# A change to a kernel

A Trainium2 kernel in raw Bass for eight cores. Each change is traced through the code before it is run; then its result is given, and at the end why.

## The inputs

From the reference program:

~~~python
kernel_name = 'mk_macaron_d1_jaxref_1024_c74e7c'
~~~

The reference program's inputs, by name, type and shape, before any split over the cores:

~~~text
L0_attn_x: float32 [8, 4096, 1024]
L0_attn_w: float32 [1024]
L0_attn_u: float32 [1024]
L0_attn_mix_k: float32 [1024]
L0_attn_mix_v: float32 [1024]
L0_attn_mix_r: float32 [1024]
L0_attn_Wk: float32 [1024, 1024]
L0_attn_Wv: float32 [1024, 1024]
L0_attn_Wr: float32 [1024, 1024]
L0_attn_Wo: float32 [1024, 1024]
L0_ffn_w_gate: float32 [4096, 1024]
L0_ffn_w_up: float32 [4096, 1024]
L0_ffn_w_down: float32 [1024, 4096]
~~~

## The kernel

This version passes the check below. Parts that the changes do not touch are left out, as marked.

~~~python
import contextlib
import numpy as np
import concourse.bass as bass
import concourse.mybir as mybir
from concourse.bass_utils import run_bass_kernel_spmd
F32 = mybir.dt.float32
BF16 = mybir.dt.bfloat16
F16 = mybir.dt.float16
F8 = mybir.dt.float8e4
ALU = mybir.AluOpType
ACT = mybir.ActivationFunctionType
AXX = mybir.AxisListType.X
P = 128
NEG = -1.0e30
RMAGIC = 12582912.0
HMAGIC = 1536.0
def _flat(t):
    return int(np.prod(t.shape[1:]))
def ap2(t, off, n, pcnt=P):
    return bass.AP(t, off, [[_flat(t), pcnt], [1, n]])
def ap3(t, off, d1, s1, d2, s2=1, pcnt=P):
    return bass.AP(t, off, [[_flat(t), pcnt], [s1, d1], [s2, d2]])
class Sig:
    def __init__(self, nc, ctx, name, table):
        self.sem = ctx.enter_context(nc.semaphore(name))
        self.n = 0
        self.whole = name in table
        self.at = table.setdefault(name, {})
    def tick(self, key=None, by=1):
        self.n += by
        if key is not None:
            self.at[key] = self.n
        return self.sem
    def val(self, key):
        return self.at[key] if self.whole else self.at.get(key, 1)
def build_pass(table, T, C, II):
    NCT = C // P
    TT = 512
    NSUB = TT // P
    NT = T // TT
    IW = 512
    NIW = II // IW
    NIC = II // P
    NST = NIW * NSUB
    ND = 8
    NJ = NIC // ND
    NW = 11
    NW0 = 5
    NFIRST = 3
    UB = 4096
    XW = TT + 16
    KD = 4
    NSLOT = NCT + 2
    SUM_BANK = (0, 1, 6)
    SLOT_FIRST = {0: 0, 1: 2, 2: 5, 3: 8, 4: 11, 5: 14, 6: 17, 7: 20, 8: 23, 9: 26}
    SLOT_LATER = {4: 0, 5: 5, 6: 10, 7: 15, 8: 20, 9: 24}
    nc = bass.Bass("TRN2", target_bir_lowering=False, dynamic_dma_scratch_size=1024)
    x_in = nc.dram_tensor("x", [T, C], F32, kind="ExternalInput").ap()
    out = nc.dram_tensor("out", [T, C], F32, kind="ExternalOutput").ap()
    wf_in = nc.dram_tensor("Wffn", [24, P, UB], F32, kind="ExternalInput").ap()
    wa_in = nc.dram_tensor("Watt", [16, P, UB // 2], F32, kind="ExternalInput").ap()
    prm_d = nc.dram_tensor("prm", [P, 5 * NCT], F32, kind="ExternalInput").ap()
    scr_f = nc.dram_tensor("scr_f", [24, P, UB], F8, kind="Internal").ap()
    scr_a = nc.dram_tensor("scr_a", [16, P, UB // 2], BF16, kind="Internal").ap()
    scr_x1 = nc.dram_tensor("scr_x1", [T, C], F32, kind="Internal").ap()
    scr_x2 = nc.dram_tensor("scr_x2", [T, C], F32, kind="Internal").ap()
    ctx = contextlib.ExitStack()
    with ctx:
        def sbt(name, shape, dt=F32):
            return ctx.enter_context(nc.sbuf_tensor(name, shape, dt))
        def sig(name):
            return Sig(nc, ctx, name, table)
        dv = sig("dve_done")
        ac = sig("act_done")
        pe = sig("pe_done")
        po = sig("pool_done")
        prm_in = sig("params_landed")
# ... lines 78 to 80 left out
        at_st = [sig(f"attn_chunk_stored{i}") for i in range(2)]
        w_in = [sig(f"unit_landed{i}") for i in range(NW)]
        x_ld = sig("x_landed")
        x_st = sig("x_stored")
# ... lines 85 to 87 left out
        psA = ctx.enter_context(nc.psum_tensor("psA", [P, 8, 512], F32))
        def psum(bank, n, pcnt=P):
            return ap2(psA, bank * 512, n, pcnt)
        prm = sbt("prm_sb", [P, 5 * NCT])
        wneg = sbt("wneg", [P, NCT])
# ... lines 93 to 114 left out
        dsc = [sbt(f"dsc{f}", [P, NSUB]) for f in range(2)]
        hm = sbt("hm", [P, NSUB, NIW // 2 + 1])
        ha = sbt("ha", [P, NSUB])
        wkd = sbt("wkd", [P, 1])
        prepd = sbt("prepd", [P, 1])
        hs = sbt("hs", [P, NSUB])
        xs = sbt("xs", [P, NSUB, C])
        xqT = sbt("xqT", [P, NCT, TT], F16)
        sctx = contextlib.ExitStack()
        def sb0(name, shape, dt=F32):
            return sctx.enter_context(nc.sbuf_tensor(name, shape, dt))
        atf = [sb0(f"atf{i}", [P, UB // 2]) for i in range(2)]
        atb = [sb0(f"atb{i}", [P, UB // 2], BF16) for i in range(2)]
        sctx.close()
        sctx = contextlib.ExitStack()
        atw = sb0("atw", [P, UB])
        junk = sb0("junk", [P, UB], F16)
        sctx.close()
        kvr_sb = [sbt(nm, [P, NCT, TT], F16) for nm in ("k_sb", "v_sb", "sr_sb")]
        k_sb, v_sb, sr_sb = kvr_sb
        sctx = contextlib.ExitStack()
        ring = [sb0(f"ring{i}", [P, UB // 2], BF16) for i in range(NW0)]
        gate = [sb0(f"gate{i}", [P, IW]) for i in range(4)]
        lctx = contextlib.ExitStack()
        cen0 = [lctx.enter_context(nc.sbuf_tensor(f"cen0{i}", [P, C], F32)) for i in range(NSUB)]
        xq0 = [lctx.enter_context(nc.sbuf_tensor(f"xq0{i}", [P, C], F16)) for i in range(NSUB)]
        lctx.close()
        hbuf = sb0("hbuf", [P, NSUB, II], F16)
        wctx = contextlib.ExitStack()
        def sb1(name, shape, dt=F32):
            return wctx.enter_context(nc.sbuf_tensor(name, shape, dt))
        wch = [ap2(sb1(f"wch{i}", [P, UB]), 0, UB) for i in range(6)] + [ap2(atw, 0, UB), ap2(xs, 0, UB)]
        qf = sb1("qf", [P, UB], F16)
        q8 = [sb1(f"q8{i}", [P, UB], F8) for i in range(2)]
        wctx.close()
        ring += [sb0(f"ring{i}", [P, UB // 2], BF16) for i in range(NW0, NW)]
        ring8 = [r.bitcast(F8) for r in ring]
        hqT = sb0("hqT", [P, NIC, TT], F16)
        xnT = sb0("xnT", [P, NCT, XW], BF16)
        lrp = [sb0(f"lrp{i}", [P, NCT, TT], BF16) for i in range(2)]
        rwk = lrp[1]
        wctx = contextlib.ExitStack()
        ob = sb1("ob", [P, TT + 1])
        pb = sb1("pb", [P, TT + 1])
        qb = sb1("qb", [P, TT + 1])
        bv = sb1("bv", [P, TT])
        eb = [sb1(f"eb{i}", [P, 3, TT]) for i in range(2)]
        dn = [sb1(f"dn{i}", [P, TT]) for i in range(2)]
        nm = [sb1(f"nm{i}", [P, TT]) for i in range(2)]
        wctx.close()
        wctx = contextlib.ExitStack()
        cen = [sb1(f"cen{i}", [P, C]) for i in range(NSUB)]
        xq = [sb1(f"xq{i}", [P, C], F16) for i in range(NSUB)]
        xn = [sb1(f"xn{i}", [P, C], BF16) for i in range(NSUB)]
        wctx.close()
        sctx.close()
        units = []
        for r in range(NT + 1):
            if r < NT:
                units += [("gu0", r, k) for k in range(2 * NIW)]
            if r >= 1:
                units += [("wo", r - 1, k) for k in range(4)]
            if r < NT:
                units += [("dn0", r, k) for k in range(ND)]
            if r >= 1:
                units += [("gu1", r - 1, k) for k in range(2 * NIW)]
            if r < NT:
                units += [("kvr", r, k) for k in range(12)]
            if r >= 1:
                units += [("dn1", r - 1, k) for k in range(ND)]
        unit_no = {u: n for n, u in enumerate(units)}
        N0 = 2 * NIW
        def slot(n):
            return n % NW0 if n < N0 else (5, 6, 7, 8, 9, 10, 1, 2, 3, 4, 0)[(n - N0) % NW]
        def before(n):
            if n < N0:
                return n - NW0
            return N0 - NW0 + n - N0 - (NW - NW0) if n < N0 + NW else n - NW
        def unit_src(ph, k):
            if ph in ("gu0", "gu1"):
                return scr_f[(k % 2) * 8 + k // 2, :, :]
            if ph in ("dn0", "dn1"):
                return scr_f[16 + k, :, :]
            if ph == "kvr":
                return scr_a[k, :, :]
            return scr_a[12 + k, :, :]
        def x_rows(t, i):
            return bass.AP(t.tensor, i * TT * C, [[C, P], [P * C, NSUB], [1, C]])
        def sync_prog(e):
            e.dma_start(prm[:], prm_d[:, :]).then_inc(prm_in.tick("all", 16), 16)
            e.dma_start(xs[:], x_rows(x_in, 0)).then_inc(x_ld.tick(("lnx", 0), 16), 16)
            def chunk(m):
                e.dma_start(wch[m % 8], wf_in[m, :, :]).then_inc(ch_in[m % 8].tick(m, 16), 16)
            def ternary_store(m):
                e.wait_ge(dv.sem, dv.val(("tern", m)))
                e.dma_start(scr_f[m, :, :], q8[m % 2][:]).then_inc(q8_st[m % 2].tick(m, 16), 16)
            def turn_xq(f, t, src=xq):
                for sub in range(NSUB):
                    e.wait_ge(dv.sem, dv.val(("xq", f, t, sub)))
                    e.dma_start_transpose(ap3(xqT, sub * P, NCT, TT, P), src[sub][:]
                                          ).then_inc(xqT_in[sub].tick((f, t), 16), 16)
            def turn_xn(t):
                for sub in range(NSUB):
                    e.wait_ge(dv.sem, dv.val(("xn", t, sub)))
                    e.dma_start_transpose(ap3(xnT, 16 + sub * P, NCT, XW, P), xn[sub][:]
                                          ).then_inc(xnT_in[sub].tick(t, 16), 16)
            def turn_hq(f, t, sub):
                e.wait_ge(dv.sem, dv.val(("hq", f, t, sub)))
                e.dma_start_transpose(ap3(hqT, sub * P, NIC, TT, P), ap2(hbuf, sub * II, II)
                                      ).then_inc(hqT_in[sub].tick((f, t), 16), 16)
            def after(ph, t, k):
                if ph in ("gu0", "gu1"):
                    f = int(ph == "gu1")
                    if k == 2 * NIW - 3:
                        turn_hq(f, t, 0)
                    if k == 2 * NIW - 2:
                        turn_hq(f, t, 1)
                    if k == 2 * NIW - 1:
                        turn_hq(f, t, 2)
                        turn_hq(f, t, 3)
                if ph == "dn0" and t >= 1 and k == 4:
                    turn_xq(1, t - 1)
                if ph == "wo" and t == NT - 1 and k == 3:
                    turn_xq(1, t)
                if ph == "gu0" and t == 0 and k == 15:
                    e.dma_start(xs[:], x_rows(x_in, 0)).then_inc(x_ld.tick(("d1", 0), 16), 16)
                if ph == "dn0" and t == 0 and k == ND - 1:
                    turn_xn(0)
                if ph == "gu1" and t + 1 < NT and k == 3:
                    turn_xn(t + 1)
                if ph == "kvr" and t + 1 < NT and k == 11:
                    turn_xq(0, t + 1)
                if ph == "gu0" and k == 1 and t >= 2:
                    e.wait_ge(dv.sem, dv.val(("dev", 1, t - 2, NSUB - 1)))
                    e.dma_start(x_rows(out, t - 2), xs[:]).then_inc(x_st.tick(("out", t - 2), 16), 16)
                if ph == "gu0" and k == 6 and t >= 1:
                    if t >= 2:
                        e.wait_ge(x_st.sem, x_st.val(("out", t - 2)))
                    else:
                        e.wait_ge(dv.sem, dv.val(("xread", 0, t)))
                    e.dma_start(xs[:], x_rows(scr_x1, t - 1)).then_inc(x_ld.tick(("wo", t - 1), 16), 16)
                if ph == "dn0" and k == 1 and t >= 1:
                    e.wait_ge(dv.sem, dv.val(("x2", t - 1, NSUB - 1)))
                    e.dma_start(x_rows(scr_x2, t - 1), xs[:]).then_inc(x_st.tick(("x2", t - 1), 16), 16)
                if ph == "dn0" and k == 5 and t >= 1:
                    e.wait_ge(dv.sem, dv.val(("xread", 1, t - 1)))
                    e.wait_ge(x_st.sem, x_st.val(("x2", t - 1)))
                    e.dma_start(xs[:], x_rows(x_in, t)).then_inc(x_ld.tick(("d1", t), 16), 16)
                r = t + 1 if ph == "gu1" else t
                if r < NT and ((ph == "gu1" and k == 1) or (ph == "kvr" and r == 0 and k == 0)):
                    e.wait_ge(dv.sem, dv.val(("dev", 0, r, NSUB - 1)))
                    e.dma_start(x_rows(scr_x1, r), xs[:]).then_inc(x_st.tick(("x1", r), 16), 16)
                if r + 1 < NT and ((ph == "gu1" and k == 10) or (ph == "kvr" and r == 0 and k == 3)):
                    e.wait_ge(dv.sem, dv.val(("xn", r, NSUB - 1)))
                    e.wait_ge(x_st.sem, x_st.val(("x1", r)))
                    e.dma_start(xs[:], x_rows(x_in, r + 1)).then_inc(x_ld.tick(("lnx", r + 1), 16), 16)
                if ph == "dn1" and t < NT - 1 and k == 1:
                    if t + 2 < NT:
                        e.wait_ge(dv.sem, dv.val(("xread", 0, t + 2)))
                    else:
                        e.wait_ge(dv.sem, dv.val(("xn", t + 1, NSUB - 1)))
                        e.wait_ge(x_st.sem, x_st.val(("x1", t + 1)))
                    e.wait_ge(x_st.sem, x_st.val(("x2", t)))
                    e.dma_start(xs[:], x_rows(scr_x2, t)).then_inc(x_ld.tick(("d2", t), 16), 16)
                if ph == "dn1" and t == NT - 2 and k == ND - 1:
                    e.wait_ge(dv.sem, dv.val(("dev", 1, t, NSUB - 1)))
                    e.dma_start(x_rows(out, t), xs[:]).then_inc(x_st.tick(("out", t), 16), 16)
                    e.wait_ge(x_st.sem, x_st.val(("out", t)))
                    e.dma_start(xs[:], x_rows(scr_x1, t + 1)).then_inc(x_ld.tick(("wo", t + 1), 16), 16)
            used_up = [0]
            def unit_load(n):
                ph, t, k = units[n]
                if before(n) >= 0:
                    e.wait_ge(pe.sem, pe.val(("unit", before(n))))
                    while used_up[0] <= before(n):
                        used_up[0] += 1
                        after(*units[used_up[0] - 1])
                if t == 0 and ph in ("gu0", "dn0"):
                    m = (k % 2) * 8 + k // 2 if ph == "gu0" else 16 + k
                    e.wait_ge(q8_st[m % 2].sem, q8_st[m % 2].val(m))
                if ph in ("kvr", "wo") and t == 0:
                    a = k + (12 if ph == "wo" else 0)
                    e.wait_ge(at_st[a % 2].sem, at_st[a % 2].val(a))
                dst = ring[slot(n)] if ph in ("kvr", "wo") else ring8[slot(n)]
                e.dma_start(dst[:], unit_src(ph, k)).then_inc(w_in[slot(n)].tick(n, 16), 16)
            for m in range(7):
                chunk(m)
            e.wait_ge(dv.sem, dv.val(("xread", 0, 0)))
            chunk(7)
            for m in range(16):
                if m < 8:
                    e.wait_ge(dv.sem, dv.val(("t1", m)))
                    chunk(m + 8)
                ternary_store(m)
                if m == 0:
                    turn_xq(0, 0, xq0)
                if 9 <= m <= 11:
                    unit_load(2 * (m - 9))
                    if m < 11:
                        unit_load(2 * (m - 9) + 1)
            for n in range(NW0, N0):
                unit_load(n)
                if n >= 11:
                    ternary_store(n + 5)
            for m in range(21, 24):
                ternary_store(m)
            e.wait_ge(dv.sem, dv.val("prep"))
            for n in range(N0, len(units)):
                unit_load(n)
            for n in range(len(units) - NW, len(units)):
                e.wait_ge(pe.sem, pe.val(("unit", n)))
                after(*units[n])
            e.wait_ge(dv.sem, dv.val(("dev", 1, NT - 1, NSUB - 1)))
            e.dma_start(x_rows(out, NT - 1), xs[:]).then_inc(x_st.tick(("out", NT - 1), 16), 16)
            e.wait_ge(x_st.sem, x_st.val(("out", NT - 1)))
        def gpsimd_prog(e):
            def own():
                e.wait_ge(po.sem, po.n)
            e.memset(mhalf[:], -0.5).then_inc(po.tick(), 1)
            def root(key):
                e.wait_ge(dv.sem, dv.val(("var", key)))
                var = ap3(mv, 1, NSUB, 2, 1)
                e.tensor_scalar(ve[:], var, 1.0e-5, None, ALU.add).then_inc(po.tick(), 1)
                own()
                e.tensor_tensor(ry[:], ve[:], mhalf[:], ALU.pow).then_inc(po.tick(), 1)
                own()
                e.tensor_tensor(rt[:], ry[:], ry[:], ALU.mult).then_inc(po.tick(), 1)
                own()
                e.tensor_tensor(rt[:], rt[:], ve[:], ALU.mult).then_inc(po.tick(), 1)
                own()
                e.tensor_scalar(rt[:], rt[:], -0.5, 1.5, ALU.mult, ALU.add).then_inc(po.tick(), 1)
                own()
                e.tensor_tensor(rstd[:], ry[:], rt[:], ALU.mult).then_inc(po.tick(("rstd", key)), 1)
            def cast(a):
                e.wait_ge(at_in[a % 2].sem, at_in[a % 2].val(a))
                if a >= 2:
                    e.wait_ge(at_st[a % 2].sem, at_st[a % 2].val(a - 2))
                e.tensor_copy(atb[a % 2][:], atf[a % 2][:]).then_inc(po.tick(("cast", a)), 1)
# ... lines 353 to 362 left out
        def scalar_prog(e):
            def own():
                e.wait_ge(ac.sem, ac.n)
            e.wait_ge(prm_in.sem, prm_in.val("all"))
            e.activation(wneg[:], ap2(prm, 0, NCT), ACT.Exp).then_inc(ac.tick("wexp"), 1)
            def abs_sum(m):
                e.wait_ge(ch_in[m % 8].sem, ch_in[m % 8].val(m))
                own()
                e.activation(junk[:], wch[m % 8], ACT.Abs, accum_out=red[:, m:m + 1]
                             ).then_inc(ac.tick(("abs", m)), 1)
            def scaled(m):
                if m % 8 == 0:
                    e.wait_ge(dv.sem, dv.val(("winv", m // 8)))
                if m % 2 and m < 16:
                    e.wait_ge(dv.sem, dv.val(("abs", m)))
                own()
                e.activation(wch[m % 8], wch[m % 8], ACT.Identity, bias=magic[:],
                             scale=winv[:, m // 8:m // 8 + 1]).then_inc(ac.tick(("scaled", m)), 1)
            for nb in range(0, 8, 2):
                abs_sum(nb)
            for m in range(8):
                scaled(m)
                if m in (2, 4, 6):
                    abs_sum(m + 6)
            abs_sum(14)
            def down_chunk(m):
                e.wait_ge(dv.sem, dv.val(("t1", m - 8)))
                e.dma_start(wch[m % 8], wf_in[m, :, :]).then_inc(ch_in[m % 8].tick(m, 16), 16)
            for m in range(8, 11):
                scaled(m)
            down_chunk(16)
            def prep_side(n):
                if n < 7:
                    down_chunk(17 + n)
                if n < 5:
                    scaled(11 + n)
                elif n < 19 and (n - 5) % 2 == 0:
                    abs_sum(16 + (n - 5) // 2)
                elif n == 18:
                    abs_sum(23)
                elif 20 <= n < 28:
                    scaled(16 + n - 20)
            def cast_load(a):
                if a >= 2:
                    e.wait_ge(po.sem, po.val(("cast", a - 2)))
                e.dma_start(atf[a % 2][:], wa_in[a, :, :]).then_inc(at_in[a % 2].tick(a, 16), 16)
            def cast_store(a):
                e.wait_ge(po.sem, po.val(("cast", a)))
                e.dma_start(scr_a[a, :, :], atb[a % 2][:]).then_inc(at_st[a % 2].tick(a, 16), 16)
            gate_free = [0] * 4
            def wkv_slot(t, i):
                if i < NCT:
                    b = i % 2
                    e.wait_ge(dv.sem, dv.val(("A", t, i)))
                    e.activation(ap2(eb[b], 0, 2 * TT), ap2(eb[b], 0, 2 * TT), ACT.Exp
                                 ).then_inc(ac.tick(), 1)
                if 1 <= i <= NCT:
                    b = (i - 1) % 2
                    e.wait_ge(dv.sem, dv.val(("B", t, i - 1)))
                    e.activation(dn[b][:], dn[b][:], ACT.Ln, bias=ones[:, 0:1]).then_inc(ac.tick(), 1)
                    own()
                    e.activation(dn[b][:], dn[b][:], ACT.Exp, scale=-1.0
                                 ).then_inc(ac.tick(("rec", t, i - 1)), 1)
                if i < NCT:
                    b = i % 2
                    e.activation(ap2(eb[b], 2 * TT, TT), ap2(eb[b], 2 * TT, TT), ACT.Sigmoid
                                 ).then_inc(ac.tick(("ex", t, i)), 1)
            def gu(f, t, side=None):
                for n in range(NST):
                    iw, sub = n // NSUB, n % NSUB
                    e.wait_ge(pe.sem, pe.val(("g", f, t, n)))
                    if gate_free[n % 4]:
                        e.wait_ge(dv.sem, gate_free[n % 4])
                    e.activation(gate[n % 4][:], psum(2 * (n % 4), IW), ACT.Silu,
                                 scale=gsc[f][:, sub:sub + 1]).then_inc(ac.tick(("gate", f, t, n)), 1)
                    gate_free[n % 4] = dv.val(("h", f, t, n))
                    if side is not None:
                        side(n)
            for r in range(NT + 1):
                s0 = KD if r >= 2 else 0
                starts = SLOT_LATER if r >= 2 else SLOT_FIRST
                def wkv_side(n):
                    for i in range(s0, NCT + 1):
                        if starts[i + 1] == n:
                            wkv_slot(r - 1, i)
                if r < NT:
                    gu(0, r, wkv_side if r >= 1 else prep_side)
                else:
                    for i in range(s0, NCT + 1):
                        wkv_slot(r - 1, i)
                if r >= 1:
                    gu(1, r - 1)
                if r == 0:
                    cast_load(0)
                    cast_load(1)
                    for a in range(16):
                        cast_store(a)
                        if a + 2 < 16:
                            cast_load(a + 2)
                    for i in range(2):
                        e.wait_ge(at_st[i].sem, at_st[i].val(14 + i))
                if r < NT:
                    for m in range(3):
                        for dch in range(NCT):
                            e.wait_ge(pe.sem, pe.val(("kvr", r, m, dch)))
                            e.activation(ap2(kvr_sb[m], dch * TT, TT), psum((m * NCT + dch) % 8, TT),
                                         ACT.Sigmoid if m == 2 else ACT.Copy
                                         ).then_inc(ac.tick(("kvr", r, m, dch)), 1)
                if 1 <= r < NT:
                    for i in range(KD):
                        wkv_slot(r, i)
        def vector_prog(e):
            def own():
                e.wait_ge(dv.sem, dv.n)
            e.memset(ones[:], 1.0).then_inc(dv.tick("ones"), 1)
            e.memset(magic[:], RMAGIC).then_inc(dv.tick(), 1)
            e.memset(stO[:], NEG).then_inc(dv.tick(), 1)
            e.memset(stP[:], 0.0).then_inc(dv.tick(), 1)
            e.memset(stQ[:], 0.0).then_inc(dv.tick(), 1)
            e.wait_ge(ac.sem, ac.val("wexp"))
            e.tensor_scalar(wneg[:], wneg[:], -1.0, None, ALU.mult).then_inc(dv.tick(), 1)
            def abs_sum(m):
                e.wait_ge(ch_in[m % 8].sem, ch_in[m % 8].val(m))
                e.tensor_reduce(red[:, m:m + 1], wch[m % 8], AXX, ALU.add,
                                apply_absolute_value=True).then_inc(dv.tick(("abs", m)), 1)
            def weight_mean(oi):
                e.wait_ge(ac.sem, ac.val(("abs", 8 * oi + (7 if oi == 2 else 6))))
                own()
                e.tensor_reduce(acc[:, oi:oi + 1], red[:, 8 * oi:8 * oi + 8], AXX, ALU.add
                                ).then_inc(dv.tick(("acc", oi)), 1)
                e.wait_ge(pe.sem, pe.val(("sum", oi)))
                e.tensor_scalar(wmean[:, oi:oi + 1], psum(SUM_BANK[oi], 1), 1.0 / (C * II), 1.0e-5,
                                ALU.mult, ALU.max).then_inc(dv.tick(("summed", oi)), 1)
                own()
                e.reciprocal(winv[:, oi:oi + 1], wmean[:, oi:oi + 1]).then_inc(dv.tick(("winv", oi)), 1)
                if oi < 2:
                    e.tensor_scalar(wk127[:, oi:oi + 1], wmean[:, oi:oi + 1], 1.0 / 127.0, None,
                                    ALU.mult).then_inc(dv.tick(), 1)
                else:
                    e.tensor_scalar(wkd[:], wmean[:, 2:3], 0.5, None, ALU.mult).then_inc(dv.tick(), 1)
            def ternary(m):
                b = m % 2
                own()
                e.wait_ge(ac.sem, ac.val(("scaled", m)))
                e.tensor_scalar(qf[:], wch[m % 8], RMAGIC, 1.0, ALU.subtract, ALU.min
                                ).then_inc(dv.tick(("t1", m)), 1)
                own()
                if m >= 2:
                    e.wait_ge(q8_st[b].sem, q8_st[b].val(m - 2))
                e.tensor_scalar(q8[b][:], qf[:], -1.0, None, ALU.max, saturate=False
                                ).then_inc(dv.tick(("tern", m)), 1)
            def prep_rest():
                for m in range(10, 16):
                    ternary(m)
                    yield
                for _ in range(12):
                    yield
                weight_mean(2)
                yield
                for m in range(16, 24):
                    ternary(m)
                    yield
                for i in range(2):
                    e.wait_ge(q8_st[i].sem, q8_st[i].val(22 + i))
                e.memset(prepd[:], 0.0).then_inc(dv.tick("prep"), 1)
            def stats(key):
                for sub in range(NSUB):
                    for j in range(2):
                        e.bn_stats(st6[:, sub, 6 * j:6 * j + 6], ap2(xs, sub * C + 512 * j, 512)
                                   ).then_inc(dv.tick(), 1)
                    yield
                own()
                for sub in range(NSUB):
                    e.bn_aggr(mv[:, sub, :], ap3(st6, sub * 12, 2, 6, 6)
                              ).then_inc(dv.tick(("var", key)), 1)
                yield
            def ln_quant(f, t, cen=cen, xq=xq):
                for _ in stats(("q", f, t)):
                    pass
                own()
                for sub in range(NSUB):
                    e.tensor_scalar(cen[sub][:], ap2(xs, sub * C, C), mv[:, sub, 0:1], None,
                                    ALU.subtract).then_inc(dv.tick(("xread", f, t)), 1)
                own()
                for sub in range(NSUB):
                    e.tensor_reduce(amax[:, sub:sub + 1], cen[sub][:], AXX, ALU.max,
                                    apply_absolute_value=True).then_inc(dv.tick(), 1)
                own()
                e.wait_ge(po.sem, po.val(("rstd", ("q", f, t))))
                e.tensor_tensor(amax[:], amax[:], rstd[:], ALU.mult).then_inc(dv.tick(), 1)
# ... lines 553 to 587 left out
            def ln_attn(t):
                r_now[0] = t
                own()
                if t:
                    e.tensor_copy(ap3(xnT, 15, NCT, XW, 1), ap3(xnT, 15 + TT, NCT, XW, 1)
                                  ).then_inc(dv.tick(), 1)
                else:
                    e.memset(ap3(xnT, 15, NCT, XW, 1), 0.0).then_inc(dv.tick(), 1)
                yield from stats(("n", t))
# ... lines 597 to 657 left out
            def wkv_C(t, ct):
                b = ct % 2
                own()
                e.wait_ge(ac.sem, ac.val(("rec", t, ct)))
                e.tensor_tensor(nm[b][:], nm[b][:], dn[b][:], ALU.mult).then_inc(dv.tick(), 1)
                own()
                e.tensor_tensor(ap2(rwk, ct * TT, TT), nm[b][:], ap2(sr_sb, ct * TT, TT), ALU.mult
                                ).then_inc(dv.tick(("rwk", t)), 1)
                yield
            def wkv_begin(t):
                e.wait_ge(ac.sem, ac.val(("kvr", t, 2, NCT - 1)))
                if t + 1 < NT:
                    for sub in range(NSUB):
                        e.wait_ge(xqT_in[sub].sem, xqT_in[sub].val((0, t + 1)))
                own()
            def wkv_slot(t, i):
                if i == 0:
                    wkv_begin(t)
                if i < NCT:
                    yield from wkv_A(t, i)
                if 1 <= i <= NCT:
                    yield from wkv_B(t, i - 1)
                if i >= 2:
                    yield from wkv_C(t, i - 2)
            def wkv(t, i0, i1):
                for i in range(i0, i1):
                    yield from wkv_slot(t, i)
            def wkv_paced(t, starts, pace):
                step = 0
                for i, at in starts.items():
                    while step < at:
                        yield
                        step += 1
                    k = 0
                    for _ in wkv_slot(t, i):
                        k += 1
                        if k % pace == 0:
                            yield
                            step += 1
# ... lines 697 to 712 left out
            def gu(f, t, bg, pace):
                for n in range(NST):
                    iw, sub = n // NSUB, n % NSUB
                    if iw == 0 and turned_before:
                        e.wait_ge(hqT_in[sub].sem, hqT_in[sub].val(turned_before[-1]))
                    e.wait_ge(pe.sem, pe.val(("u", f, t, n)))
                    e.wait_ge(ac.sem, ac.val(("gate", f, t, n)))
                    e.scalar_tensor_tensor(ap2(hbuf, sub * II + iw * IW, IW), psum(2 * (n % 4) + 1, IW),
                                           usc[f][:, sub:sub + 1], gate[n % 4][:], ALU.mult, ALU.mult
                                           ).then_inc(dv.tick(("h", f, t, n)), 1)
                    if iw % 2 and iw < NIW - 1:
                        own()
                        e.tensor_reduce(hm[:, sub, iw // 2:iw // 2 + 1],
                                        ap2(hbuf, sub * II + (iw - 1) * IW, 2 * IW), AXX, ALU.max,
                                        apply_absolute_value=True).then_inc(dv.tick(), 1)
                    if iw >= NIW - 2:
                        own()
                        c = NIW // 2 - 1 + iw - (NIW - 2)
                        e.tensor_reduce(hm[:, sub, c:c + 1], ap2(hbuf, sub * II + iw * IW, IW), AXX,
                                        ALU.max, apply_absolute_value=True).then_inc(dv.tick(), 1)
                    if iw == NIW - 1:
                        quant_h(f, t, sub)
                    for _ in range(pace):
                        next(bg, None)
                turned_before.append((f, t))
                for _ in bg:
                    pass
            turned_before = []
            def down_out(f, t):
                for sub in range(NSUB):
                    e.wait_ge(pe.sem, pe.val(("dn", f, t, sub)))
                    e.scalar_tensor_tensor(ap2(xs, sub * C, C), psum(2 * sub, C), dsc[f][:, sub:sub + 1],
                                           ap2(xs, sub * C, C), ALU.mult, ALU.add
                                           ).then_inc(dv.tick(("dev", f, t, sub)), 1)
            e.wait_ge(x_ld.sem, x_ld.val(("lnx", 0)))
            ln_quant(0, 0, cen0, xq0)
            for nb in range(1, 8, 2):
                abs_sum(nb)
            weight_mean(0)
            for m in range(8):
                ternary(m)
                if m in (3, 5, 7):
                    abs_sum(m + 6)
            abs_sum(15)
            weight_mean(1)
            own()
            e.tensor_scalar(gsc[0][:], amax[:], wk127[:, 0:1], None, ALU.mult).then_inc(dv.tick("gsc0"), 1)
            e.tensor_scalar(usc[0][:], amax[:], wk127[:, 1:2], None, ALU.mult).then_inc(dv.tick(), 1)
            for m in range(8, 10):
                ternary(m)
            for sub in range(NSUB):
                e.wait_ge(xqT_in[sub].sem, xqT_in[sub].val((0, 0)))
            for r in range(NT + 1):
                s0 = KD if r >= 2 else 0
                if r < NT:
                    gu(0, r, prep_rest() if r == 0 else wkv_paced(r - 1, SLOT_FIRST, 3) if r == 1
                       else wkv_paced(r - 1, SLOT_LATER, 2), 1)
                else:
                    for _ in wkv(r - 1, s0, NSLOT):
                        pass
                if r >= 1:
                    e.wait_ge(x_ld.sem, x_ld.val(("wo", r - 1)))
                    for sub in range(NSUB):
                        e.wait_ge(pe.sem, pe.val(("wo", r - 1, sub)))
                        e.tensor_tensor(ap2(xs, sub * C, C), psum(2 * sub, C), ap2(xs, sub * C, C), ALU.add
                                        ).then_inc(dv.tick(("x2", r - 1, sub)), 1)
# ... lines 779 to 784 left out
                if r >= 1:
                    gu(1, r - 1, ln_attn(r) if r < NT else iter(()), 3)
                elif r < NT:
                    for _ in ln_attn(r):
                        pass
                if r < NT:
                    e.wait_ge(pe.sem, pe.val(("kvr", r, 0, NCT - 1)))
                    for _ in lerp(2, lrp[0]):
                        pass
# ... lines 794 to 802 left out
        def tensor_prog(e):
            e.wait_ge(dv.sem, dv.val("ones"))
            def weight_sum(oi):
                e.wait_ge(dv.sem, dv.val(("acc", oi)))
                e.matmul(psum(SUM_BANK[oi], 1), ones[:], acc[:, oi:oi + 1], start=True, stop=True
                         ).then_inc(pe.tick(("sum", oi)), 1)
            weight_sum(0)
            weight_sum(1)
# ... lines 811 to 813 left out
            def bank(b):
                if dv_out[b]:
                    e.wait_ge(dv.sem, dv_out[b])
                if ac_out[b]:
                    e.wait_ge(ac.sem, ac_out[b])
                dv_out[b] = ac_out[b] = 0
                return b
            def landed(u):
                n = unit_no[u]
                e.wait_ge(w_in[slot(n)].sem, w_in[slot(n)].val(n))
                return slot(n)
            def used(u):
                pe.at[("unit", unit_no[u])] = pe.n
            def gu(f, t):
                ph = f"gu{f}"
                for iw in range(NIW):
                    for sub in range(NSUB):
                        n = iw * NSUB + sub
                        b = 2 * (n % 4)
                        if iw == 0:
                            e.wait_ge(xqT_in[sub].sem, xqT_in[sub].val((f, t)))
                        for j, nm_ in ((0, "g"), (1, "u")):
                            s = landed((ph, t, 2 * iw + j)) if sub == 0 else slot(unit_no[(ph, t, 2 * iw + j)])
                            bank(b + j)
                            for ct in range(NCT):
                                mm = e.matmul(psum(b + j, IW), ap2(xqT, ct * TT + sub * P, P),
                                              bass.AP(ring8[s], ct * IW, [[UB, P], [1, IW]]),
                                              start=(ct == 0), stop=(ct == NCT - 1))
                            mm.then_inc(pe.tick((nm_, f, t, n)), 1)
                            if sub == NSUB - 1:
                                used((ph, t, 2 * iw + j))
                        ac_out[b] = ac.val(("gate", f, t, n))
                        dv_out[b + 1] = dv.val(("h", f, t, n))
                        if f == 0 and t == 0 and n == 18:
                            bank(6)
                            weight_sum(2)
                            dv_out[6] = dv.val(("summed", 2))
            def down(f, t):
                ph = f"dn{f}"
                def block(k, sub):
                    s = slot(unit_no[(ph, t, k)])
                    for j in range(NJ):
                        for cw in range(2):
                            mm = e.matmul(psum(2 * sub + cw, 512),
                                          ap2(hqT, (k * NJ + j) * TT + sub * P, P),
                                          bass.AP(ring8[s], j * C + cw * 512, [[UB, P], [1, 512]]),
                                          start=(k == 0 and j == 0), stop=(k == ND - 1 and j == NJ - 1))
                    mm.then_inc(pe.tick(("dn", f, t, sub)), 1)
                    if sub == NSUB - 1:
                        used((ph, t, k))
                for sub in range(NSUB):
                    e.wait_ge(hqT_in[sub].sem, hqT_in[sub].val((f, t)))
                    bank(2 * sub)
                    bank(2 * sub + 1)
                    for k in range(NFIRST):
                        if sub == 0:
                            landed((ph, t, k))
                        block(k, sub)
                for k in range(NFIRST, ND):
                    landed((ph, t, k))
                    for sub in range(NSUB):
                        block(k, sub)
                for sub in range(NSUB):
                    dv_out[2 * sub] = dv_out[2 * sub + 1] = dv.val(("dev", f, t, sub))
            def kvr(t):
                for m in range(3):
                    e.wait_ge(dv.sem, dv.val(("lerp", m, t)))
                    for k in range(4):
                        s = landed(("kvr", t, m * 4 + k))
                        for j in range(2):
                            dch = k * 2 + j
                            b = bank((m * NCT + dch) % 8)
                            for ct in range(NCT):
                                mm = e.matmul(psum(b, TT), ap2(ring[s], (j * NCT + ct) * P, P),
                                              ap2(lrp[m % 2], ct * TT, TT),
                                              start=(ct == 0), stop=(ct == NCT - 1))
                            mm.then_inc(pe.tick(("kvr", t, m, dch)), 1)
                            ac_out[b] = ac.val(("kvr", t, m, dch))
                        used(("kvr", t, m * 4 + k))
            def wo(t):
                e.wait_ge(dv.sem, dv.val(("rwk", t)))
                for k in range(4):
                    s = landed(("wo", t, k))
                    for sub in range(NSUB):
# ... lines 898 to 900 left out
                        for j in range(2):
                            for cw in range(2):
                                mm = e.matmul(psum(2 * sub + cw, 512),
                                              ap2(rwk, (k * 2 + j) * TT + sub * P, P),
                                              ap2(ring[s], j * C + cw * 512, 512),
                                              start=(k == 0 and j == 0), stop=(k == 3 and j == 1))
                        mm.then_inc(pe.tick(("wo", t, sub)), 1)
                    used(("wo", t, k))
                for sub in range(NSUB):
# ... lines 910 to 923 left out
        with nc.Block() as block:
# ... lines 925 to 928 left out
            block.tensor(tensor_prog)
    return nc
def build_nc(T=4096, C=1024, II=4096):
    table = {}
    build_pass(table, T, C, II)
    return build_pass(table, T, C, II)
def kernel(L0_attn_x, L0_attn_w, L0_attn_u, L0_attn_mix_k, L0_attn_mix_v,
           L0_attn_mix_r, L0_attn_Wk, L0_attn_Wv, L0_attn_Wr, L0_attn_Wo,
           L0_ffn_w_gate, L0_ffn_w_up, L0_ffn_w_down):
    x = np.ascontiguousarray(np.asarray(L0_attn_x, dtype=np.float32))
    B, T, C = x.shape
    II = int(L0_ffn_w_gate.shape[0])
    def rows_units(w):
        w = np.asarray(w, np.float32).reshape(8, 512, 8, 128)
        return w.transpose(0, 3, 2, 1).reshape(8, 128, 4096)
    def cols_units(w, n):
        w = np.asarray(w, np.float32).reshape(C, n, -1, 128)
        return w.transpose(1, 3, 2, 0).reshape(n, 128, -1)
    def proj_units(w):
        w = np.asarray(w, np.float32).reshape(4, 2, 128, 8, 128)
        return w.transpose(0, 4, 1, 3, 2).reshape(4, 128, 2048)
    prm = np.stack([np.asarray(p, np.float32).reshape(C // 128, 128).T
                    for p in (L0_attn_w, L0_attn_u, L0_attn_mix_k, L0_attn_mix_v, L0_attn_mix_r)],
# ... lines 952 to 963 left out
    outp = np.stack([np.asarray(res.results[b]["out"], dtype=np.float32)
                     for b in range(B)], axis=0)
    return np.ascontiguousarray(outp)
~~~

## The check

Each version is built for the chip and then run in the instruction-level simulator with its race detector on. The run must end, and the outputs must be finite and agree with the reference within bounds. A version can fail by a data race, a semaphore race, a deadlock, NaN or inf, wrong values, a read of memory that it has not written, or a refusal by the build. The simulator fills memory that was never written with NaN and refuses most reads of bytes that still belong to an earlier tile.

## Change 1, to the kernel above

~~~diff
--- before.py
+++ after.py
@@ -147,9 +147,9 @@
         qf = sb1("qf", [P, UB], F16)
         q8 = [sb1(f"q8{i}", [P, UB], F8) for i in range(2)]
         wctx.close()
+        hqT = sb0("hqT", [P, NIC, TT], F16)
         ring += [sb0(f"ring{i}", [P, UB // 2], BF16) for i in range(NW0, NW)]
         ring8 = [r.bitcast(F8) for r in ring]
-        hqT = sb0("hqT", [P, NIC, TT], F16)
         xnT = sb0("xnT", [P, NCT, XW], BF16)
         lrp = [sb0(f"lrp{i}", [P, NCT, TT], BF16) for i in range(2)]
         rwk = lrp[1]
@@ -183,9 +183,9 @@
             if r >= 1:
                 units += [("dn1", r - 1, k) for k in range(ND)]
         unit_no = {u: n for n, u in enumerate(units)}
-        N0 = 2 * NIW
+        N0 = 2 * NIW + ND
         def slot(n):
-            return n % NW0 if n < N0 else (5, 6, 7, 8, 9, 10, 1, 2, 3, 4, 0)[(n - N0) % NW]
+            return n % NW0 if n < N0 else (5, 6, 7, 8, 9, 10, 4, 0, 1, 2, 3)[(n - N0) % NW]
         def before(n):
             if n < N0:
                 return n - NW0
@@ -236,7 +236,8 @@
                     turn_xq(1, t - 1)
                 if ph == "wo" and t == NT - 1 and k == 3:
                     turn_xq(1, t)
-                if ph == "gu0" and t == 0 and k == 15:
+                if ph == "dn0" and t == 0 and k == 0:
+                    e.wait_ge(dv.sem, dv.val(("t1", 23)))
                     e.dma_start(xs[:], x_rows(x_in, 0)).then_inc(x_ld.tick(("d1", 0), 16), 16)
                 if ph == "dn0" and t == 0 and k == ND - 1:
                     turn_xn(0)
@@ -282,13 +283,15 @@
                     e.wait_ge(x_st.sem, x_st.val(("out", t)))
                     e.dma_start(xs[:], x_rows(scr_x1, t + 1)).then_inc(x_ld.tick(("wo", t + 1), 16), 16)
             used_up = [0]
+            def progress(n):
+                e.wait_ge(pe.sem, pe.val(("unit", n)))
+                while used_up[0] <= n:
+                    used_up[0] += 1
+                    after(*units[used_up[0] - 1])
             def unit_load(n):
                 ph, t, k = units[n]
                 if before(n) >= 0:
-                    e.wait_ge(pe.sem, pe.val(("unit", before(n))))
-                    while used_up[0] <= before(n):
-                        used_up[0] += 1
-                        after(*units[used_up[0] - 1])
+                    progress(before(n))
                 if t == 0 and ph in ("gu0", "dn0"):
                     m = (k % 2) * 8 + k // 2 if ph == "gu0" else 16 + k
                     e.wait_ge(q8_st[m % 2].sem, q8_st[m % 2].val(m))
@@ -312,12 +315,16 @@
                     unit_load(2 * (m - 9))
                     if m < 11:
                         unit_load(2 * (m - 9) + 1)
-            for n in range(NW0, N0):
+            for n in range(NW0, 2 * NIW):
                 unit_load(n)
-                if n >= 11:
-                    ternary_store(n + 5)
-            for m in range(21, 24):
-                ternary_store(m)
+            for k in range(ND):
+                ternary_store(16 + k)
+                if k == 1:
+                    unit_load(2 * NIW)
+                    unit_load(2 * NIW + 1)
+                    progress(2 * NIW - 1)
+                if k >= 2:
+                    unit_load(2 * NIW + k)
             e.wait_ge(dv.sem, dv.val("prep"))
             for n in range(N0, len(units)):
                 unit_load(n)
@@ -396,12 +403,14 @@
                     down_chunk(17 + n)
                 if n < 5:
                     scaled(11 + n)
-                elif n < 19 and (n - 5) % 2 == 0:
-                    abs_sum(16 + (n - 5) // 2)
-                elif n == 18:
-                    abs_sum(23)
-                elif 20 <= n < 28:
-                    scaled(16 + n - 20)
+                if n in (8, 10, 13, 15, 18, 20, 23, 25):
+                    abs_sum(16 + (8, 10, 13, 15, 18, 20, 23, 25).index(n))
+                if n == 27:
+                    scaled(16)
+                    scaled(17)
+                if n == NST - 1:
+                    for m in range(18, 24):
+                        scaled(m)
             def cast_load(a):
                 if a >= 2:
                     e.wait_ge(po.sem, po.val(("cast", a - 2)))
@@ -453,6 +462,7 @@
                 if r >= 1:
                     gu(1, r - 1)
                 if r == 0:
+                    e.wait_ge(dv.sem, dv.val(("t1", 23)))
                     cast_load(0)
                     cast_load(1)
                     for a in range(16):
@@ -515,13 +525,16 @@
                 for m in range(10, 16):
                     ternary(m)
                     yield
-                for _ in range(12):
+                for _ in range(20):
                     yield
                 weight_mean(2)
                 yield
-                for m in range(16, 24):
+                ternary(16)
+                ternary(17)
+                for _ in range(5):
+                    yield
+                for m in range(18, 24):
                     ternary(m)
-                    yield
                 for i in range(2):
                     e.wait_ge(q8_st[i].sem, q8_st[i].val(22 + i))
                 e.memset(prepd[:], 0.0).then_inc(dv.tick("prep"), 1)
@@ -844,7 +857,7 @@
                                 used((ph, t, 2 * iw + j))
                         ac_out[b] = ac.val(("gate", f, t, n))
                         dv_out[b + 1] = dv.val(("h", f, t, n))
-                        if f == 0 and t == 0 and n == 18:
+                        if f == 0 and t == 0 and n == 26:
                             bank(6)
                             weight_sum(2)
                             dv_out[6] = dv.val(("summed", 2))
~~~

### Trace

1. Diff, in order.
 - `hqT` is allocated before `ring5..10`.
 - `N0` goes from 16 to 24, and the slot tuple changes.
 - The `("d1", 0)` load of `xs` moves to `dn0` k=0 behind `("t1", 23)`.
 - `progress` is split out of `unit_load`.
 - Sync issues stores 16..23 and unit loads 16..23 interleaved, with one `progress(15)`.
 - Scalar moves `abs_sum(16..23)` and `scaled(16..23)`, and waits on `("t1", 23)` before `cast_load(0)`.
 - Vector moves `weight_mean(2)` and `ternary(16..23)`.
 - Tensor moves `weight_sum(2)` (bank 6) from n=18 to n=26.

2. Layout, in bytes after `hbuf`. The scratch set is `wch0..5` at 16384 each (0..98304), `qf` to 106496, and `q8` to 114688. Over it now lie `hqT` (32·512·2 = 32768) at 0..32768, exactly `wch0` and `wch1`, and `ring5..10` at 32768..57344, which is `wch2` and half of `wch3`. `xnT` still starts at 57344, so everything later keeps its offset and the total is unchanged. `ring0..4` sit before `gate` and `hbuf`, clear of every `wch`.

3. Can a transpose into `hqT` hit chunk 16 or 17, which use `wch0` and `wch1`? Vector background steps: n=0..5 run `ternary(10..15)`, n=6..25 are the 20 empty yields, n=26 runs `weight_mean(2)`, and n=27 runs `ternary(16)`, `ternary(17)` and the first of five yields. n=28..31 take the other four. `quant_h` runs from n=28 (`iw == NIW - 1`). Its body is left out, but the key `("hq", f, t, sub)` that it serves needs all of `hbuf` for that sub, so it follows n=27. `turn_hq` waits on that key, and the Vector queue is FIFO, so both `t1` reads are finished. Scalar's `scaled` writes come before them through `ac.val(("scaled", m))`, and the chunk DMAs through `ch_in` in `abs_sum`. That is ordered.

4. Do the moved reductions line up? Scalar does `abs_sum(16)` at n=8 and `abs_sum(23)` at n=25. Chunk 23 was issued at n=6 (17+6) after `("t1", 15)`, which Vector reaches at n=5, and `scaled(15)` was done at Scalar n=4. `weight_mean(2)` waits for abs 23 at Vector n=26, later than Scalar n=25. All eight columns of `red` come from Scalar, so the wait covers them.

5. PSUM for the sum. At Tensor n=26 the matmul banks are 4 and 5. `bank(6)` waits for gate 23, the last reader of bank 6, then `weight_sum(2)` waits for acc 2. Vector supplies acc 2 after h(26), whose matmuls were issued earlier. `dv_out[6]` makes n=27's `bank(6)` wait for `("summed", 2)`. The banks do not collide and no cycle appears. The Trainium skill's PSUM page demands semaphore guards per bank and quadrant, and these waits are such guards.

6. Scalar n=27: gate 27 comes first, then `scaled(16)` waits for winv 2 from Vector n=26. Of Scalar, Vector's h(27) needs only gate 27, then `ternary(16)` needs `scaled(16)`. There is no mutual wait. At n=31 `scaled(18..23)` follow gate 31, whose `gate_free` is h(27), issued before the ternaries. Each was loaded and waited on in `abs_sum`.

7. Sync for units 5..15: `before(n)` = n-5, at most 10, and their `q8_st` values belong to stores 0..15, already issued. Dropping the interleaved stores blocks nothing, since no `ternary(18)` or later runs until Vector has left n=31, and `ternary(16)` needs only store 14.

8. Sync for k=0..7. Stores 16 and 17 wait for Vector n=27. Unit 16 goes to slot 1 after unit 11 (slot 1), and unit 17 to slot 2 after unit 12. `progress(15)` waits for the last `gu0` matmul and issues four `turn_hq`, needing Vector through n=31 only. At k=2, store 18 waits for `ternary(18)`, which needs stores 16 and `scaled(18)`; both are available. Unit 18 goes to slot 3 after 13; unit 19 to 4 after 14; unit 20 to 0 after 15.

9. Could k=5 hang? Unit 21 uses slot 1 and waits for unit 16, used at `block(0, 3)`. In the first phase Tensor needs only units 16, 17 and 18 and the four `hqT_in`, all issued. Then `after(dn0, 0, 0)` waits for `("t1", 23)`. That needs `tern` 22, which waits for store 20. Stores 16..21 have been issued by then. It does not hang. k=6 and k=7 wait for units 17 and 18, both in the first phase. Vector's final wait on `q8_st` 22 and 23 is then met.

10. Is `xs` safe? It holds chunk 23 as `wch[7]`. The d1 load follows `("t1", 23)`, and that is its last reader. Its consuming lines (779 to 784) are left out, but the `x_ld` tick order is still lnx 0, then d1 0. `cast_load(0)` writes `atf`, over `atw` (chunk 22), after the same key. Pool's cast writes `atb` over `junk`, after abs 23 by the same chain.

11. Slots from N0=24: `before(n)` is 24-5+n-24-6 = n-11 up to n=34. Units 24..29 take fresh slots 5..10. Unit 30 takes slot 4 after unit 19 (slot 4), 31 slot 0 after 20, 32 slot 1 after 21, 33 slot 2 after 22, 34 slot 3 after 23. Unit 35 takes slot 5 after 24. Every reuse pairs with its own slot's previous unit, and the period of 11 continues. Rings 5..10 overlay `wch2` and `wch3` (chunks 18, 19), and `e.wait_ge(dv.sem, dv.val("prep"))` stands before unit 24.

12. `progress` bookkeeping: `used_up` is 16 after `progress(15)`, 19 after unit 23, and no later call goes backwards except harmlessly (unit 24 asks for 13). `turn_xn(0)` fires at unit 34 through unit 23, before any load needs kvr consumption (unit 35). The tail loop starts at len-11, where `used_up` ends.

13. `xnT`, `lrp`, `cen` and `xn` over `wch3..5`, `qf` and `q8`: Vector's first such writes in round 0 follow `prep_rest`, including its waits for stores 22 and 23; `turn_xn` waits for xn. Bodies of `lerp` and `ln_attn` are partly left out, with offsets unchanged. `wkd` is written at n=26, and the `own()` in `ternary(16)` separates it from any use at n=28.

14. Weighing: the riskiest access is the early transpose into `hqT` over `wch0` and `wch1`, closed by `e.wait_ge(dv.sem, dv.val(("hq", f, t, sub)))` behind `ternary(17)` at n=27. The riskiest wait is `("t1", 23)` in sync, closed by stores 16..21 being issued first. No fault was found, so the forecast is a pass.

Verdict before the run: it passes the check (chance of passing: 89 in 100).

### Result

The version passed the check. It also gave the right result on a Trainium2 chip.

## Why change 1 passed

A near version failed with a data race:

~~~text
RaceCondition: Single-core race (core 0)
WRITE(hqT) without proper synchronization with prior op WRITE(wch2) which is Activation instruction #76, but this WRITE is only synchronized with Activation instructions through #72. The current op is SDMA packets on HWDGE queue of SP (qSPDynamicHW) engines 0,1,2,3,4,5,6,7,8,9,10,11,12,13,14,15 (#58 on engine 0).
Prior Instruction I-2187 : ACT Activation out=[dt.float32@wch2_set:[[4096, 128], [1, 4096]]] in=[dt.float32@wch2_set:[[4096, 128], [1, 4096]], dt.float32@magic_set:[[1, 128], [1, 1]], dt.float32@winv_set+2:[[3, 128], [1, 1]], 0] func=ActivationFunctionType.Identity  update:S[act_done]++1
[cut]
~~~

From that version to this one:

~~~diff
--- before.py
+++ after.py
@@ -148,7 +148,7 @@
         q8 = [sb1(f"q8{i}", [P, UB], F8) for i in range(2)]
         wctx.close()
+        hqT = sb0("hqT", [P, NIC, TT], F16)
         ring += [sb0(f"ring{i}", [P, UB // 2], BF16) for i in range(NW0, NW)]
         ring8 = [r.bitcast(F8) for r in ring]
-        hqT = sb0("hqT", [P, NIC, TT], F16)
         xnT = sb0("xnT", [P, NCT, XW], BF16)
         lrp = [sb0(f"lrp{i}", [P, NCT, TT], BF16) for i in range(2)]
@@ -463,4 +463,5 @@
                     gu(1, r - 1)
                 if r == 0:
+                    e.wait_ge(dv.sem, dv.val(("t1", 23)))
                     cast_load(0)
                     cast_load(1)
~~~

The riskiest access is the transpose into `hqT`, which now runs while the chunk buffers under it were recently in use. `hqT` is allocated before `ring5..10`, so it covers bytes 0 to 32768 of the overlay: exactly `wch0` and `wch1`, chunks 16 and 17. Vector finishes `ternary(16)` and `ternary(17)` at n=27. Each `turn_hq` opens with `e.wait_ge(dv.sem, dv.val(("hq", f, t, sub)))`, a count ticked from n=28 on, so the transpose follows both reads.

The near version allocated the six rings first (24576 bytes), putting `hqT` at 24576 to 57344: half of `wch1`, all of `wch2` and half of `wch3`. `scaled(18)` writes `wch2` in place, but only after gate 31.

The message names that pair: a WRITE(hqT) from the SP queue against Activation instruction #76 on `wch2`. Counting the eight `down_chunk` DMAs, #72 is gate 28 and #76 is `scaled(18)`. The transpose is therefore likely that of sub 0, whose `hq` key vouches for the Scalar stream only through gate 28.

The other line that differs, the wait on `("t1", 23)` before `cast_load(0)`, does not touch this pair: it keeps the load of `atf` behind Vector's read of chunk 22 in `atw`. Moving `hqT` is what removes the reported race.

Now the rings hold `wch2` and half of `wch3`, and their first load stands behind `e.wait_ge(dv.sem, dv.val("prep"))`. The rule comes from the message and the code: a write over reused bytes must be ordered after the old owner's last access.

The trace in hindsight. The forecast was right. Steps 2 and 3 decided it: the byte map, then the `hq` key behind `ternary(17)`. Step 11 closed the other half with `prep`. Recounted, the offsets, the slots and the n-11 distances agree. Step 3 relied on the left-out body of `quant_h`, and step 13 on the partly left-out `lerp` and `ln_attn`. The pass under the race detector bears out those orderings for this version, and the right result on the chip agrees with them.

To carry over. When a change lets work start before earlier users of overlaid memory are done, recompute in bytes which old buffers the new owner covers, and check that its wait follows the last access of each.
